# A change to a kernel

A Trainium2 kernel in raw Bass. Each change is traced through the code before it is run; then its result is given, and at the end why.

## The inputs

From the reference program:

~~~python
kernel_name = 'mk_xattn_ffn_d1_seqx_r4_3b887f'
~~~

The reference program's inputs, by name, type and shape:

~~~text
x: float32 [8, 512, 256]
ctx_1024: float32 [8, 1024, 256]
mask_BxS2_bf1: bool [8, 1024]
L0_xattn_Wq: float32 [1024, 256]
L0_xattn_Wkv: float32 [2048, 256]
L0_xattn_Wout: float32 [256, 1024]
L0_xattn_b_out: float32 [256]
L0_ffn_ln1_g: float32 [256]
L0_ffn_ln1_b: float32 [256]
L0_ffn_w1: float32 [1024, 256]
L0_ffn_b1: float32 [1024]
L0_ffn_ln2_g: float32 [1024]
L0_ffn_ln2_b: float32 [1024]
L0_ffn_w2: float32 [256, 1024]
L0_ffn_b2: float32 [256]
~~~

## The kernel

This version passes the check below. Parts that the changes do not touch are left out, as marked.

~~~python
from contextlib import ExitStack
import concourse.bass as bass
from concourse import mybir
ALU = mybir.AluOpType
ACT = mybir.ActivationFunctionType
F32 = mybir.dt.float32
F32R = mybir.dt.float32r
BF16 = mybir.dt.bfloat16
U8 = mybir.dt.uint8
P = 128
B, NQ, NKV, D = 8, 512, 1024, 256
HEADS, DH = 16, 64
QT = NQ // P
DC = D // P
QUAD = 4
PAIR = QUAD // 2
QUADS = HEADS // QUAD
STEPS = B * QUADS
SLOTS = QUAD * QT
KC = NKV // P
NH = NKV // 512
HID = 1024
HC = HID // P
EPS = 1e-5
MASKED = 3e38
LARGEST = 3.4e38
# ... lines 27 to 41 stand in the diff
HALVES = 2
CHUNKS = D // DH
KEYS = 256
TOKENS = NQ // HALVES
def step(at):
    return QUADS * at[0] + at[1]
def valid(at, dn):
    return not isinstance(at[0], int) or 0 <= step(at) + dn < STEPS
def wait(eng, sem, i, per, off):
    if isinstance(i, int) and per * i + off <= 0:
        return
    assert isinstance(i, int) or per + off > 0
    eng.wait_ge(sem, per * i + off)
def wait_batch(eng, sem, at, per, off):
    wait(eng, sem, at[0], per, off)
def wait_step(eng, sem, at, per, off):
    wait(eng, sem, at[0], per * QUADS, per * at[1] + off)
# ... lines 59 to 65 stand in the diff
    eng.sem_inc(passed, 1)
def at_lag(s, lag):
    x = (s - lag) % SLOTS
    return (s - lag) // SLOTS, x // QT, x % QT
def run_loop(eng, body):
    body((-1, QUADS - 1))
    for q in range(QUADS):
        body((0, q))
    with eng.Fori(1, B - 1) as b:
        for q in range(QUADS):
            body((b, q))
    for q in range(QUADS):
        body((B - 1, q))
    body((B, 0))
class Weights:
    def __init__(self, sb):
        self.t1, self.t2 = sb("t1", [P, DC, HID], F32R), sb("t2", [P, HC, D], F32R)
# ... lines 83 to 85 left out
def first_stage(nc, x, b_out, w1T, w2T, b1, n2, b2, weights, xnT, y, b1_kept):
    with ExitStack() as ctx:
        sb = lambda name, shape, dt=F32: ctx.enter_context(nc.sbuf_tensor(name, shape, dt))
        sem = lambda name: ctx.enter_context(nc.semaphore(name))
        rows, xn, yrow = sb("n_rows", [P, QT, D]), sb("n_xn", [P, QT, D]), sb("n_y", [P, QT, D])
        xnt = sb("n_xnt", [P, DC, NQ])
# ... lines 92 to 95 left out
        w1_raw, w2_raw = sb("w1_raw", [P, DC * HID]), sb("w2_raw", [P, HC * D])
# ... lines 97 to 101 left out
        ps = ctx.enter_context(nc.psum_tensor("n_ps", [P, DC, NQ], F32))
        sum_ps = ctx.enter_context(nc.psum_tensor("sum_ps", [P, 512], F32))
        n2_ps = ctx.enter_context(nc.psum_tensor("n2_ps", [P, 512], F32))
        loaded, bias_in, const, ident0 = sem("n_loaded"), sem("n_bias_in"), sem("n_const"), sem("n_ident0")
# ... lines 106 to 110 left out
        with nc.Block() as block:
            @block.sync
            def _(sp):
                sp.dma_start(rows[:], x[0].rearrange("(t p) d -> p t d", p=P)).then_inc(loaded, 16)
# ... lines 115 to 117 left out
                for dst, src in ((b1_raw, b1), (b2_row, b2)):
                    sp.dma_start(dst[:], src.unsqueeze(0).partition_broadcast(dst.shape[0])).then_inc(vec_in, 16)
# ... lines 120 to 122 left out
                for t in range(HALVES):
                    for h in range(HALVES):
                        first = 0 if h == t else DC
                        sp.dma_start(xnT[0, t, :, first:first + DC],
# ... lines 127 to 147 left out
            def _(pe):
# ... lines 149 to 154 left out
                for c in range(DC):
                    for t in range(QT):
                        last = pe.transpose(ps[:, c, t * P:(t + 1) * P], xn[:, t, c * P:(c + 1) * P], ident[:])
# ... lines 158 to 165 left out
            def _(act):
                for w, src, dst in ((1, w2_raw, below), (0, w1_raw, above)):
                    act.wait_ge(w_in[w], 16)
                    act.activation(dst[:], src[:], ACT.Abs, accum_out=abs_part[:, w:w + 1]).then_inc(absed, 1)
                act.wait_ge(const, 2)
                act.wait_ge(vec_in, 48)
                for c in range(HC):
                    last = act.activation(n2_cols[:, c], ones[:], ACT.Copy, scale=n2_sb[:, c:c + 1])
                last.then_inc(n2_ready, 1)
                act.wait_ge(turned, 1)
                act.activation(xnt[:], ps[:], ACT.Copy).then_inc(copied, 1)
            @block.vector
            def _(dve):
                dve.wait_ge(loaded, 16)
# ... lines 180 to 189 left out
                for t in range(QT):
                    last = dve.tensor_scalar(xn[:, t], rows[:, t], mv[:, t, 0:1], rstd[:, t:t + 1],
                                             ALU.subtract, ALU.mult)
# ... lines 193 to 199 left out
                then(dve.tensor_scalar(w_mean[:], sum_ps[:, 0:2], 1.0 / (HID * D), 1e-5, ALU.mult, ALU.max))
                then(dve.reciprocal(w_scale[:], w_mean[:]))
                then(dve.reciprocal(w_mean[:], w_scale[:]))
                for w, src, t in ((1, w2_raw, weights.t2), (0, w1_raw, weights.t1)):
                    scale = w_scale[:, w:w + 1]
                    then(dve.tensor_scalar(above[:], src[:], scale, 0.5, ALU.mult, ALU.is_gt))
                    then(dve.tensor_scalar(below[:], src[:], scale, -0.5, ALU.mult, ALU.is_lt))
                    dve.tensor_tensor(t[:].rearrange("p c n -> p (c n)"), above[:], below[:], ALU.subtract)\
# ... lines 208 to 210 left out
                then(dve.tensor_scalar(b1_scaled[:], b1_raw[:], w_scale[0:2, 0:1], None, ALU.mult))
                then(dve.tensor_copy(b1_hi[:], b1_scaled[:]))
                then(dve.tensor_tensor(b1_parts[:], b1_scaled[:], b1_hi[:].bitcast(F32), ALU.subtract))
# ... lines 214 to 216 left out
                dve.scalar_tensor_tensor(weights.shift_row[:], n2_ps[:, 0:D], w_mean[:, 1:2], b2_row[:],
                                         ALU.mult, ALU.add)
def attention_stage(nc, x, b_out, ctxT, mask, wq, wk, wv, wo, xnT, y):
    with ExitStack() as ctx:
        sb = lambda name, shape, dt=F32: ctx.enter_context(nc.sbuf_tensor(name, shape, dt))
        sem = lambda name: ctx.enter_context(nc.semaphore(name))
        raw_w, raw_in = sb("raw_w", [P, 2, 512]), sb("raw_in", [P, RAW, 512])
        ctx_hi, ctx_lo = (sb(f"ctx_{x}", [P, KC // HALVES, CHUNKS, P], F32R) for x in ("hi", "lo"))
        xn_hi, xn_lo = (sb(f"xn_{x}", [P, CHUNKS, TOKENS], F32R) for x in ("hi", "lo"))
        wq_hi, wq_lo = (sb(f"wq_{x}", [P, CHUNKS, QUAD * DH], F32R) for x in ("hi", "lo"))
        wk_hi, wk_lo = (sb(f"wk_{x}", [P, CHUNKS, QUAD * DH], F32R) for x in ("hi", "lo"))
        wv_hi, wv_lo = (sb(f"wv_{x}", [P, CHUNKS, QUAD * DH], F32R) for x in ("hi", "lo"))
        wo_hi, wo_lo = (sb(f"wo_{x}", [P, PAIR, D], F32R) for x in ("hi", "lo"))
        q_hi, q_lo = (sb(f"q_{x}", [P, PAIR, 2, NQ], F32R) for x in ("hi", "lo"))
        k_hi, k_lo = (sb(f"k_{x}", [P, QUAD, 512], F32R) for x in ("hi", "lo"))
# ... lines 232 to 234 left out
        unit_raw = sb("unit_raw", [P, 2, 512])
        u_half, u_raw = sb("u_half", [P, NQ]), sb("u_raw", [P, PAIR, NQ])
        u_hi, u_lo = (sb(f"u_{x}", [P, PAIR, NQ], F32R) for x in ("hi", "lo"))
# ... lines 238 to 240 left out
        low = sb("low", [P, SLOTS])
# ... lines 242 to 244 left out
        rowsum, rinv = sb("rowsum", [P, SLOTS]), sb("rinv", [P, SLOTS])
        ident = sb("ident", [P, P])
        s_ps = ctx.enter_context(nc.psum_tensor("s_ps", [P, 2, NH, 512], F32))
        t_ps = ctx.enter_context(nc.psum_tensor("t_ps", [P, 2, NQ], F32))
        m_ps = ctx.enter_context(nc.psum_tensor("m_ps", [P, HALVES, 512], F32))
        ident0, ident_ready = sem("ident0"), sem("ident_ready")
        bout_in, half_set, x_in = sem("bout_in"), sem("half_set"), sem("x_in")
        x_stat, x_aggr, x_vared, x_rstded = sem("x_stat"), sem("x_aggr"), sem("x_vared"), sem("x_rstded")
        x_normed, y_added = sem("x_normed"), sem("y_added")
        tile_stored = sem("tile_stored")
# ... lines 255 to 260 stand in the diff
        done = {k: sem(f"done_{k}") for k in PER_QUAD}
        freed = {k: sem(f"freed_{k}") for k in "kq"}
        o_copied, o_half = sem("o_copied"), sem("o_half")
        u_summed = sem("u_summed")
        scored, masked, exped = sem("scored"), sem("masked"), sem("exped")
        inverted, normed = sem("inverted"), sem("normed")
        turned, taken = sem("turned"), [sem("taken_act"), sem("taken_dve")]
        pv = sem("pv")
# ... lines 269 to 272 left out
        passed_dve, passed_pool, passed_sp = sem("passed_dve"), sem("passed_pool"), sem("passed_sp")
        passed_pe = sem("passed_pe")
        def unit_to_evacuate(s):
            if (s - 1) % SLOTS not in UNITS:
                return None
            kind, dn, m = UNITS[(s - 1) % SLOTS]
            return kind, dn + (s - 1) // SLOTS, m
# ... lines 280 to 285 left out
        block = ctx.enter_context(nc.Block())
        @block.sync
        def _(sp):
            def of_batch(b):
                return bass.ds(b, 1) if not isinstance(b, int) else slice(b, b + 1)
            def load_weights(at, kind, dn):
                if not valid(at, dn):
                    return
                if kind == "wq":
                    wait_step(sp, split["wv"], at, 2, 2 * dn)
                elif kind == "wk":
                    wait_step(sp, split["wo"], at, 2, 2 * dn - 2)
                elif kind == "wv":
                    wait_step(sp, split["wq"], at, 2, 2 * dn + 2)
                else:
                    if valid(at, 1):
                        wait_step(sp, split["wk"], at, 2, 4)
                    else:
                        wait_step(sp, split["wo"], at, 2, 0)
                w = {"wq": wq, "wk": wk, "wv": wv, "wo": wo}[kind]
                sp.dma_start(raw_w[:, WEIGHTS.index(kind) % 2], w[turn(at, dn)]).then_inc(loaded[kind], 16)
            def double_weights(at, kind):
                if not valid(at, 1):
                    return
                hi, lo = {"wq": (wq_hi, wq_lo), "wk": (wk_hi, wk_lo), "wv": (wv_hi, wv_lo)}[kind]
                wait_step(sp, split[kind], at, 2, 4)
                for w in (hi, lo):
                    for t in range(HALVES):
                        own, other = slice(t * DH, (t + 1) * DH), slice((1 - t) * DH, (2 - t) * DH)
                        if kind != "wk":
                            sp.dma_start(w[own, DC:CHUNKS].bitcast(F32), w[other, 0:DC].bitcast(F32))\
                                .then_inc(doubled[kind], 16)
                        else:
                            to = w[own, DC:CHUNKS].rearrange("p c (a h d) -> p c a h d", a=PAIR, h=2)
                            src = w[other, 0:DC].rearrange("p c (a h d) -> p c a h d", a=PAIR, h=2)
                            for h in range(2):
                                for c in range(DC):
# ... lines 323 to 336 stand in the diff
                stand_alone(sp, passed_sp)
                if kind == "ctx":
                    sp.dma_start(dst, ctxT[of_batch(b), :, m].rearrange("o p n -> p (o n)")).then_inc(piece_in[kind, m], 16)
                else:
                    src = xnT[of_batch(b), :, :, DC * m:DC * (m + 1)]
                    sp.dma_start(dst.rearrange("p (c n) -> p c n", c=DC), src.rearrange("o t p c n -> (o t p) c n"))\
                        .then_inc(piece_in[kind, m], 16)
            def load_tile(at):
                if valid(at, 1):
                    wait_step(sp, x_normed, at, 1, 1)
                    wait_step(sp, y_added, at, 1, 1)
                    stand_alone(sp, passed_sp)
                    n = (step(at) + X_AHEAD) % STEPS
                    rows = x.rearrange("b (t p) d -> (b t) p d", p=P)
                    src = rows[n:n + 1] if isinstance(n, int) else rows[bass.ds(n, 1)]
                    sp.dma_start(x_row[:], src.rearrange("o p d -> p (o d)")).then_inc(x_in, 16)
            def store_tile_of_y(at):
                if valid(at, 1):
                    b, t = at[0] + (at[1] + X_AHEAD) // QT, (at[1] + X_AHEAD) % QT
                    wait_step(sp, y_added, at, 1, 2)
                    stand_alone(sp, passed_sp)
                    sp.dma_start(y[of_batch(b), :, t].rearrange("o p d -> p (o d)"), y_row[:]).then_inc(tile_stored, 16)
            def store_tile_of_xn(at):
                if valid(at, 1):
                    b, tile = at[0] + (at[1] + X_AHEAD) // QT, (at[1] + X_AHEAD) % QT
                    t, cols = tile // HALVES, slice(tile % HALVES * P, (tile % HALVES + 1) * P)
                    wait_step(sp, done["x"], at, 1, 2)
                    stand_alone(sp, passed_sp)
                    for h in range(HALVES):
                        first = 0 if h == t else DC
                        sp.dma_start(xnT[of_batch(b), t, :, first:first + DC, cols].rearrange("o p c q -> p (o c) q"),
                                     x_t[h * DH:(h + 1) * DH].rearrange("p (c q) -> p c q", c=DC)).then_inc(tile_stored, 16)
            def double_queries(at, dn, m):
                if not valid(at, dn):
                    return
                wait_step(sp, done["q"], at, PAIR, PAIR * dn + m + 1)
# ... lines 373 to 376 left out
            def body(at):
                b, q = at
                for kind, m in TILES_IN[:RAW]:
                    load_tile_in(at, kind, m)
                load_weights(at, "wq", 1)
                load_tile(at)
                if q == 1:
                    if not (isinstance(b, int) and b == 0):
                        wait_step(sp, done["o"], at, 2, -2)
                        stand_alone(sp, passed_sp)
                        sp.dma_start(y[of_batch(b - 1)].rearrange("o p t d -> p (o t) d"), y_sb[:]).then_inc(y_stored, 16)
                        wait_batch(sp, y_stored, at, 16, 0)
                        stand_alone(sp, passed_sp)
                    sp.dma_start(y_sb[:], y[of_batch(b)].rearrange("o p t d -> p (o t) d")).then_inc(y_loaded, 16)
                if q == QUADS - 1 and valid(at, 1):
                    wait_batch(sp, bias_ready, at, 2, 2)
                    stand_alone(sp, passed_sp)
                    sp.dma_start(mask_raw[:], mask[b + 1:b + 2, :].partition_broadcast(P) if isinstance(b, int)
                                 else mask[bass.ds(b + 1, 1), :].partition_broadcast(P)).then_inc(mask_loaded, 16)
                load_weights(at, "wk", 1)
                if valid(at, 0):
                    double_queries(at, 0, 1)
                double_weights(at, "wq")
                for kind, m in TILES_IN[RAW:2 * RAW]:
                    load_tile_in(at, kind, m)
# ... lines 402 to 411 stand in the diff
            run_loop(sp, body)
            sp.wait_ge(done["o"], 2 * STEPS)
            sp.dma_start(y[B - 1], y_sb[:]).then_inc(y_stored, 16)
            sp.wait_ge(y_stored, 16 * B)
            sp.wait_ge(tile_stored, 16 * 3 * STEPS)
        def operands(job):
# ... lines 418 to 435 stand in the diff
            pool.wait_ge(ident0, 1)
            pool.affine_select(out=ident[:], in_=ident[:], compare_op=ALU.not_equal, fill=1.0, base=0,
                               pattern=[[-1, P]], channel_multiplier=1).then_inc(ident_ready, 1)
            pool.memset(half[:], -0.5).then_inc(half_set, 1)
            pool.wait_ge(half_set, 1)
            def before_split(at, kind, dn, m):
                if kind == "us":
                    wait_step(pool, u_ready, at, QUAD, QUAD * dn + 2 * (m + 1))
                    wait_step(pool, u_half_ready, at, QUAD, QUAD * dn + 2 * (m + 1))
# ... lines 445 to 476 stand in the diff
                        stand_alone(pool, passed_pool)
                        pool.tensor_scalar(mask_bias[:, 0], mask_raw[:], -MASKED, MASKED, ALU.mult,
                                           ALU.add).then_inc(bias_ready, 1)
                    if s == 2 and q == 0 and valid(at, 0):
                        wait_step(pool, masked, at, SLOTS, 0)
                        stand_alone(pool, passed_pool)
                        pool.tensor_scalar(mask_bias[:, 1], mask_raw[:], -MASKED, MASKED, ALU.mult,
                                           ALU.add).then_inc(bias_ready, 1)
                    dn, g, j = at_lag(s, 1)
                    if valid(at, dn):
                        t = QT * g + j
                        wait_step(pool, inverted, at, SLOTS, SLOTS * dn + t + 1)
                        tile = probs[:, t % (2 * QT)]
                        stand_alone(pool, passed_pool)
                        pool.tensor_scalar(tile, tile, rinv[:, t:t + 1], 1.0, ALU.mult, ALU.mult).then_inc(normed, 1)
                    todo = unit_to_evacuate(s)
                    if todo and todo[0] in "kq" and valid(at, todo[1]):
                        kind, dn, m = todo
                        wait_step(pool, unit_hi[kind], at, PER_QUAD[kind], PER_QUAD[kind] * dn + m + 1)
# ... lines 496 to 501 stand in the diff
                    if s == X_ADD and valid(at, 1):
                        if is_first(at):
                            pool.wait_ge(bout_in, 16)
                        wait_step(pool, tile_stored, at, 16 * 3, 16 * 3)
                        pool.tensor_tensor(y_row[:], x_row[:], bout[:], ALU.add).then_inc(y_added, 1)
            run_loop(pool, body)
        @block.tensor
        def _(pe):
            def in_halves(hi, lo, at_hi, at_lo, out, rows_in, rows_with, start, stop):
                for w, v in ((hi, at_hi), (hi, at_lo), (lo, at_hi)):
                    first, final = start and w is hi and v is at_hi, stop and w is lo
# ... lines 513 to 516 left out
            def project(kind, m):
                if kind == "k":
                    pair, sub = m // 2, m % 2
                    for c in range(CHUNKS):
                        last = in_halves(wk_hi, wk_lo, ctx_hi, ctx_lo,
                                         lambda t: m_ps[:, t, 0:KEYS].rearrange("p (a k) -> p a k", a=2),
                                         lambda w: w[:, c, pair * P:(pair + 1) * P],
                                         lambda v: v[:, 2 * sub:2 * sub + 2, c], c == 0, c == CHUNKS - 1)
                elif kind == "q":
                    for c in range(CHUNKS):
                        last = in_halves(wq_hi, wq_lo, xn_hi, xn_lo, lambda t: m_ps[:, t, 0:TOKENS],
                                         lambda w: w[:, c, m * P:(m + 1) * P], lambda v: v[:, c],
                                         c == 0, c == CHUNKS - 1)
                elif kind == "v":
                    for c in range(CHUNKS):
                        last = in_halves(ctx_hi, ctx_lo, wv_hi, wv_lo, lambda t: m_ps[:, t, 0:D],
                                         lambda w: w[:, m, c], lambda v: v[:, c], c == 0, c == CHUNKS - 1)
# ... lines 534 to 540 left out
            def transpose_slot(at, dn, g, j):
                for h in range(2):
                    wait_step(pe, taken[h], at, SLOTS, SLOTS * dn + QT * g + j)
                if j == 0:
                    wait_step(pe, normed, at, SLOTS, SLOTS * dn + QT * (g + 1))
                stand_alone(pe, passed_pe)
# ... lines 547 to 555 left out
            def score(at, s):
                g, j = s // QT, s % QT
                wait_step(pe, exped, at, SLOTS, s - 1)
                if j == 0:
                    if g % 2 == 0:
                        wait_step(pe, q_copied[g // 2], at, 64, 64)
                        wait_step(pe, done["k"], at, 4, g + 2)
# ... lines 563 to 570 left out
            def values(at, dn, g, turns):
                if g == 0:
                    wait_step(pe, done["v"], at, 4, 4 * dn + 4)
                if not turns:
                    for r in range(2):
                        wait_step(pe, taken[r], at, SLOTS, SLOTS * dn + QT * (g + 1))
                now = v_sb[:, turn(at, dn) % 2]
                for j in range(QT):
                    for r in range(2):
                        out = m_ps[r * DH:(r + 1) * DH, 0].rearrange("p (t h q) -> p t h q", t=QT, h=2)
                        chunk = pt[:, j, :, r * (NQ // 2):(r + 1) * (NQ // 2)].rearrange("p h (t q) -> p t h q", t=QT)
                        last = pe.matmul(out, now[:, g, 2 * j + r], chunk, start=j == 0, stop=j == QT - 1)
                    last.then_inc(pv, 1)
            def ready(at, kind, dn, m):
                if kind == "k":
                    if m == 0:
# ... lines 587 to 601 stand in the diff
            def taken_before(at, s):
                for back in range(1, SLOTS):
                    dn, slot = (s - back) // SLOTS, (s - back) % SLOTS
                    if slot == X_UNIT and valid(at, dn + 1):
                        wait_step(pe, done["x"], at, 1, dn + 2)
                    if at_lag(slot, PV_LAG)[2] == QT - 1 and valid(at, dn + at_lag(slot, PV_LAG)[0]):
                        for taken_half in (u_half_ready, u_ready):
                            wait_step(pe, taken_half, at, QUAD,
                                      QUAD * (dn + at_lag(slot, PV_LAG)[0]) + at_lag(slot, PV_LAG)[1] + 1)
                        return
                    if slot in UNITS and valid(at, dn + UNITS[slot][1]):
                        kind, ahead, m = UNITS[slot]
                        for gone in {"v": (done["v"],), "o": (o_copied, o_half)}.get(kind) or (freed[kind],):
                            wait_step(pe, gone, at, PER_QUAD[kind], PER_QUAD[kind] * (dn + ahead) + m + 1)
                        return
            def body(at):
                for s in range(SLOTS):
# ... lines 619 to 625 left out
                    if s in UNITS and valid(at, UNITS[s][1]):
# ... lines 627 to 629 left out
                        project(kind, m).then_inc(unit[kind], 1)
                    if jv == QT - 1:
                        taken_before(at, s)
                    if s == X_UNIT and valid(at, 1):
                        wait_step(pe, x_normed, at, 1, 2)
                        for c in range(DC):
                            last = pe.transpose(m_ps[:, 1, c * P:(c + 1) * P], x_n[:, c * P:(c + 1) * P], ident[:])
                        last.then_inc(unit["x"], 1)
# ... lines 638 to 642 left out
        def _(act):
            def evacuate(at, s, kind, dn, m):
                n = PER_QUAD[kind] * dn + m
                wait_step(act, unit[kind], at, PER_QUAD[kind], n + 1)
                if kind == "v":
                    if m == 0:
                        wait_step(act, pv, at, SLOTS, SLOTS * (dn - 1))
                    chunks = v_sb[:, turn(at, dn) % 2, :, m::KC // HALVES].rearrange("p g t d -> p t g d")
                    act.activation(chunks, m_ps[:, :, 0:D].rearrange("p t (g d) -> p t g d", g=QUAD), ACT.Copy)\
# ... lines 652 to 661 stand in the diff
                    act.activation(halves(unit_raw[:, place % 2]), m_ps[:, :, 0:KEYS], ACT.Copy,
                                   scale=1.0 if kind == "k" else -DH ** -0.5).then_inc(freed[kind], 1)
            def round_unit(at, s, kind, dn, m):
# ... lines 665 to 670 stand in the diff
                act.activation(pt[:, j, 0], t_ps[:, 0], ACT.Copy).then_inc(taken[0], 1)
            def body(at):
                for s in range(SLOTS):
                    du, gu, ju = at_lag(s, U_LAG)
                    if s == X_UNIT + 1 and valid(at, 1):
                        wait_step(act, unit["x"], at, 1, 2)
                        wait_step(act, tile_stored, at, 16 * 3, 16 * 3)
                        act.activation(x_t[:], m_ps[:, 1, 0:D], ACT.Copy).then_inc(done["x"], 1)
                    if ju == QT - 1 and valid(at, du):
                        wait_step(act, pv, at, SLOTS, SLOTS * du + QT * (gu + 1))
                        wait_step(act, u_summed, at, PAIR, PAIR * du + gu // 2)
                        own, other = (slice(0, DH), slice(DH, P)) if gu % 2 == 0 else (slice(DH, P), slice(0, DH))
                        act.activation(u_half[own], m_ps[other, 0], ACT.Copy).then_inc(u_half_ready, 1)
# ... lines 684 to 689 left out
                        take_chunk(at, dt, gt, jt)
                    de, ge, je = at_lag(s, 1)
                    if valid(at, de):
                        t = QT * ge + je
                        wait_step(act, masked, at, SLOTS, SLOTS * de + t + 1)
                        if je == 0:
                            wait_step(act, turned, at, SLOTS, SLOTS * de + QT * (ge - 1))
                        act.activation(probs[:, t % (2 * QT)], s_ps[:, t % 2], ACT.Exp, bias=low[:, t:t + 1],
# ... lines 698 to 703 stand in the diff
        @block.vector
        def _(dve):
            def add_output(at, s, dn, m, half):
                n = PER_QUAD["o"] * dn + m
                dst = y_sb[:, 2 * m:2 * m + 2].rearrange("p t d -> p (t d)")
                if half == 0:
                    wait_step(dve, unit["o"], at, 2, n + 1)
                    if m == 0:
                        wait_batch(dve, y_loaded, at, 16, 16 * ((at[1] + dn) // QUADS + 1))
                    dve.tensor_tensor(dst, m_ps[:, 0], dst, ALU.add).then_inc(o_half, 1)
                else:
                    wait_step(dve, o_half, at, 2, n + 1)
                    wait_step(dve, o_copied, at, 2, n + 1)
                    dve.tensor_tensor(dst, unit_raw[:, RING.index(UNITS[(s - 1) % SLOTS]) % 2], dst, ALU.add)\
                        .then_inc(done["o"], 1)
            def take_chunk(at, dn, g, j):
                wait_step(dve, turned, at, SLOTS, SLOTS * dn + QT * g + j + 1)
                wait_step(dve, pv, at, SLOTS, SLOTS * dn + QT * g + j - 3)
                dve.tensor_copy(pt[:, j, 1], t_ps[:, 1]).then_inc(taken[1], 1)
            def body(at):
                for s in range(SLOTS):
                    for kind, dn, m in JOBS.get(s, []) if is_first(at) else ():
                        if has_job(at, kind, dn):
                            src, hi, lo = operands((kind, dn, m))
                            wait_split(dve, at, kind, dn, 2 * m + 1)
                            dve.tensor_tensor(lo, src, hi.bitcast(F32), ALU.subtract).then_inc(split[kind], 1)
                    du, gu, ju = at_lag(s, U_LAG)
                    if ju == QT - 1 and valid(at, du):
                        own = slice(0, DH) if gu % 2 == 0 else slice(DH, P)
                        wait_split(dve, at, "us", du - 1, 2 * (gu // 2 + 1))
                        wait_step(dve, pv, at, SLOTS, SLOTS * du + QT * (gu + 1))
# ... lines 735 to 742 left out
                    if valid(at, 0):
                        wait_step(dve, scored, at, SLOTS, s + 1)
                        if s == 0 and at[1] % 2 == 0:
                            wait_batch(dve, bias_ready, at, 2, 1 + at[1] // 2)
                        stand_alone(dve, passed_dve)
                        tile = s_ps[:, s % 2]
                        bias = mask_bias[:, at[1] // 2].rearrange("p (h k) -> p h k", h=NH)
                        dve.tensor_tensor_reduce(out=tile, in0=tile, in1=bias, scale=1.0, scalar=LARGEST,
                                                 op0=ALU.add, op1=ALU.min,
                                                 accum_out=low[:, s:s + 1]).then_inc(masked, 1)
                    de, ge, je = at_lag(s, 1)
                    if valid(at, de):
# ... lines 755 to 760 stand in the diff
                        add_output(at, s, *todo[1:], 1)
                    if s == X_STATS and valid(at, 1):
                        wait_step(dve, x_in, at, 16, 32)
                        dve.bn_stats(x_stats[:], x_row[:]).then_inc(x_stat, 1)
                    if s == X_MEAN and valid(at, 1):
                        wait_step(dve, x_stat, at, 1, 2)
                        stand_alone(dve, passed_dve)
                        dve.bn_aggr(x_mv[:], x_stats[:]).then_inc(x_aggr, 1)
# ... lines 769 to 771 left out
                    if s == X_NORM and valid(at, 1):
                        wait_step(dve, unit["x"], at, 1, 1)
                        wait_step(dve, x_rstded, at, 1, 2)
                        dve.tensor_scalar(x_n[:], x_row[:], x_mv[:, 0:1], x_rstd[:, 0:1],
                                          ALU.subtract, ALU.mult).then_inc(x_normed, 1)
# ... lines 777 to 782 left out
def feedforward_stage(nc, g1, n1, g2, weights, b1_kept, y, out):
    with ExitStack() as ctx:
        sb = lambda name, shape, dt=F32: ctx.enter_context(nc.sbuf_tensor(name, shape, dt))
        sem = lambda name: ctx.enter_context(nc.semaphore(name))
        t1, t2, shift_row = weights.t1, weights.t2, weights.shift_row
        ident, half = sb("ident_f", [P, P]), sb("half_f", [P, QT])
        g1_sb, n1_sb, g2_row = sb("g1_sb", [P, DC]), sb("n1_sb", [P, DC]), sb("g2_row", [P, HID])
        y_in, yb = sb("y_in", [P, 2, QT, D]), sb("yb", [P, 2, QT, D])
        z, hn, ht = sb("z", [P, 2, D]), sb("hn", [P, 2, D]), sb("ht", [P, 2, DC, P])
        ht_hi, ht_lo = sb("ht_hi", [P, 2, DC, P], F32R), sb("ht_lo", [P, 2, DC, P], F32R)
# ... lines 793 to 799 left out
        f_ps = ctx.enter_context(nc.psum_tensor("f_ps", [P, 2, HID], F32))
        g_ps = ctx.enter_context(nc.psum_tensor("g_ps", [P, HC, P], F32))
        h_ps = ctx.enter_context(nc.psum_tensor("h_ps", [P, 512], F32))
        o_ps = ctx.enter_context(nc.psum_tensor("o_ps", [P, 512], F32))
# ... lines 804 to 818 left out
        def loop(eng, body):
            body(-1)
            body(0)
            with eng.Fori(1, PAIRS - 1) as i:
# ... lines 823 to 825 left out
        block = ctx.enter_context(nc.Block())
        @block.sync
        def _(sp):
            for u in range(2):
                sp.sem_inc(out_stored[u], 16)
            def body(i):
                for n in (1, 2):
                    b = 2 * i + n
                    if not isinstance(i, int) or 0 <= b < B:
                        wait(sp, z_ready, i, TILES, QT * (n - 1))
                        wait(sp, yb_ready, i, TILES, QT * (n - 1))
                        src = y[b:b + 1] if isinstance(i, int) else y[bass.ds(b, 1)]
                        sp.dma_start(y_in[:, n % 2], src.rearrange("o p t d -> p (o t) d")).then_inc(y_in_s[n % 2], 16)
# ... lines 839 to 846 left out
            for dst, src in ((g1_sb, g1), (n1_sb, n1), (g2_row, g2.unsqueeze(0).partition_broadcast(P))):
                sp.dma_start(dst[:], src).then_inc(vec_in, 16)
# ... lines 849 to 857 left out
        def _(pool):
# ... lines 859 to 864 left out
            def body(i):
                for s in range(TILES):
                    if tile_ok(i, s, NORM_LAG):
# ... lines 868 to 873 left out
                        pool.tensor_tensor(gm[:, r], gn[:, r], g2_row[:], ALU.mult).then_inc(gm_ready, 1)
# ... lines 875 to 877 left out
                    if tile_ok(i, s, -PARTS_LEAD):
                        x = s + PARTS_LEAD
                        wait(pool, h_hi, i, TILES, x + 1)
                        pool.tensor_tensor(ht_lo[:, x % 2], ht[:, x % 2], ht_hi[:, x % 2].bitcast(F32),
                                           ALU.subtract).then_inc(h_lo, 1)
# ... lines 883 to 890 left out
        def _(pe):
            pe.wait_ge(const, 2)
            pe.wait_ge(b1_in, 16)
            def body(i):
                for s in range(TILES):
# ... lines 896 to 902 left out
                    if tile_ok(i, s, -H_LEAD):
# ... lines 904 to 906 left out
                        for c in range(DC):
                            last = pe.transpose(h_ps[:, c * P:(c + 1) * P], hn[:, x % 2, c * P:(c + 1) * P], ident[:])
                        last.then_inc(h_turned, 1)
                    if tile_ok(i, s, 0):
                        wait(pe, h_lo, i, TILES, s + 1)
                        wait(pe, gelued, i, TILES, s - 1)
                        for c in range(DC):
# ... lines 914 to 932 left out
        def _(act):
            def body(i):
                for s in range(TILES):
# ... lines 936 to 942 left out
                    if tile_ok(i, s, TURN_LAG):
# ... lines 944 to 947 left out
                        act.activation(gt_hi[:, r], g_ps[:], ACT.Copy).then_inc(g_hi, 1)
                    if tile_ok(i, s, -H_LEAD):
# ... lines 950 to 954 left out
                        for c in range(DC):
# ... lines 956 to 965 left out
        def _(dve):
            dve.memset(mv[:], 1.0).then_inc(mv_set, 1)
            dve.wait_ge(mv_set, 1)
            def normalize(dst, rows, s, kind):
                q = (s - 1) % 2
                return dve.tensor_scalar(dst, rows, mv[:, q, kind, 0:1], rstd[:, q, kind:kind + 1],
                                         ALU.subtract, ALU.mult)
            def body(i):
                for s in range(TILES):
                    q = s % 2
                    if tile_ok(i, s, OUT_LAG):
# ... lines 977 to 982 left out
                        dve.scalar_tensor_tensor(out_sb[:, u, t], o_ps[:, 0:D], weights.scale[:, 1:2], yb[:, u, t],
                                                 ALU.mult, ALU.add).then_inc(out_ready, 1)
# ... lines 985 to 999 left out
                    if stats_ok(i, s):
# ... lines 1001 to 1015 left out
                        stand_alone(dve, passed)
# ... lines 1017 to 1025 left out
                    if tile_ok(i, s, TURN_LAG):
                        r = (s - TURN_LAG) % 2
                        wait(dve, g_hi, i, TILES, s - TURN_LAG + 1)
                        dve.tensor_tensor(gt_lo[:, r], g_ps[:], gt_hi[:, r].bitcast(F32),
                                          ALU.subtract).then_inc(g_lo, 1)
                    if tile_ok(i, s, STATS_LAG):
                        r = (s - STATS_LAG) % 2
                        wait(dve, rstded, i, TILES, stats_done(s))
                        dve.scalar_tensor_tensor(gbias[:, r:r + 1], mv[:, q, 0, 0:1], -1.0, rstd[:, q, 0:1],
                                                 ALU.mult, ALU.mult).then_inc(gbiased, 1)
            loop(dve, body)
def build(nc, x, ctxT, mask, wq, wk, wv, wo, b_out, g1, n1, w1T, b1, g2, n2, w2T, b2, out):
    xnT = nc.dram_tensor("xn_scratch", (B + 1, HALVES, DH, CHUNKS, TOKENS), F32, kind="Internal").ap()
    b1_kept = nc.dram_tensor("b1_scratch", (2, HID), F32, kind="Internal").ap()
    y = nc.dram_tensor("y_scratch", (B + 1, P, QT, D), F32, kind="Internal").ap()
    with ExitStack() as ctx:
        weights = Weights(lambda name, shape, dt=F32: ctx.enter_context(nc.sbuf_tensor(name, shape, dt)))
        first_stage(nc, x, b_out, w1T, w2T, b1, n2, b2, weights, xnT, y, b1_kept)
        attention_stage(nc, x, b_out, ctxT, mask, wq, wk, wv, wo, xnT, y)
        feedforward_stage(nc, g1, n1, g2, weights, b1_kept, y, out)
def lay_out(inputs):
    import numpy as np
    get = {k: np.asarray(v) for k, v in inputs.items()}
    inner = HEADS * DH
    cols = QUAD * DH
    def quads(w):
        return np.ascontiguousarray(w.reshape(QUADS, cols, DC, P).transpose(0, 3, 2, 1)).reshape(QUADS, P, DC * cols)
    def swapped_above(w):
        heads = quads(w).reshape(QUADS, HALVES, DH, DC, PAIR, 2, DH).copy()
        heads[:, 1] = heads[:, 1, :, :, :, ::-1]
        return heads.reshape(QUADS, P, DC * cols)
# ... lines 1057 to 1059 left out
    wkv = get["L0_xattn_Wkv"]
    return {
        "x": get["x"],
        "ctxT": own_first(get["ctx_1024"].reshape(B, HALVES, KC // HALVES, P, DC, HALVES, DH))
                  .transpose(0, 1, 5, 2, 4, 3).reshape(B, P, KC // HALVES, CHUNKS * P),
        "mask": get["mask_BxS2_bf1"],
        "wq": quads(get["L0_xattn_Wq"]),
        "wk": swapped_above(wkv[:inner]),
        "wv": quads(wkv[inner:]),
        "wo": np.ascontiguousarray(get["L0_xattn_Wout"].reshape(D, QUADS, PAIR, 2 * DH).transpose(1, 3, 2, 0))
                .reshape(QUADS, P, PAIR * D),
        "b_out": get["L0_xattn_b_out"],
        "g1": np.ascontiguousarray(get["L0_ffn_ln1_g"].reshape(DC, P).T),
        "n1": np.ascontiguousarray(get["L0_ffn_ln1_b"].reshape(DC, P).T),
        "w1T": np.ascontiguousarray(get["L0_ffn_w1"].reshape(HID, DC, P).transpose(2, 1, 0)).reshape(P, DC * HID),
        "b1": get["L0_ffn_b1"],
        "g2": get["L0_ffn_ln2_g"],
        "n2": np.ascontiguousarray(get["L0_ffn_ln2_b"].reshape(HC, P).T),
        "w2T": np.ascontiguousarray(get["L0_ffn_w2"].reshape(D, HC, P).transpose(2, 1, 0)).reshape(P, HC * D),
        "b2": get["L0_ffn_b2"],
# ... lines 1080 to 1094 left out
~~~

## The check

Each version is built for the chip and then run in the instruction-level simulator with its race detector on. The run must end, and the outputs must be finite and agree with the reference within bounds. A version can fail by a data race, a semaphore race, a deadlock, NaN or inf, wrong values, a read of memory that it has not written, or a refusal by the build. The simulator fills memory that was never written with NaN and refuses most reads of bytes that still belong to an earlier tile.

## Change 1, to the kernel above

~~~diff
--- before.py
+++ after.py
@@ -27,15 +27,16 @@
 T_LAG, PV_LAG, U_LAG = 6, 7, 8
 X_STATS, X_MEAN, X_VAR, X_ADD, X_NORM = 0, 1, 3, 4, 4
 UNITS = {0: ("v", 0, 1), 1: ("q", 0, 1), 3: ("k", 0, 2), 4: ("k", 0, 3), 5: ("v", 0, 2), 7: ("v", 0, 3),
-         8: ("q", 1, 0), 9: ("o", -1, 0), 11: ("k", 1, 0), 12: ("o", -1, 1), 13: ("k", 1, 1), 15: ("v", 1, 0)}
+         8: ("q", 1, 0), 9: ("k", 1, 0), 11: ("o", -1, 0), 12: ("o", -1, 1), 13: ("k", 1, 1), 15: ("v", 1, 0)}
 X_UNIT = 6
 RING = [UNITS[s] for s in range(SLOTS) if s in UNITS and UNITS[s][0] != "v"]
 PER_QUAD = {"k": 4, "q": 2, "v": 4, "o": 2, "x": 1}
 X_AHEAD = QT + 1
-JOBS = {0: [("us", -1, 0)], 2: [("wq", 1, 0)], 3: [("xn", 1, 0)], 4: [("xn", 1, 1)], 5: [("wk", 1, 0)],
-        8: [("us", -1, 1)], 9: [("ctx", 1, 0)], 10: [("ctx", 1, 1), ("wv", 1, 0)], 11: [("ctx", 1, 2)],
-        12: [("ctx", 1, 3)], 15: [("wo", 0, 0)]}
-PIECES = {"wo": 1, "wk": 1, "ctx": 4, "wq": 1, "xn": 2, "wv": 1, "us": 2}
+JOBS = {0: [("us", -1, 0)], 2: [("wq", 1, 0)], 5: [("wk", 1, 0)], 8: [("us", -1, 1)], 10: [("wv", 1, 0)],
+        15: [("wo", 0, 0)]}
+TILE_SPLITS = {2: [("xn", 0), ("xn", 1)], 6: [("ctx", 0), ("ctx", 1)], 10: [("ctx", 2), ("ctx", 3)]}
+PIECES = {"wo": 1, "wk": 1, "wq": 1, "wv": 1, "us": 2}
+TILES_OF = {"xn": 2, "ctx": 4}
 WEIGHTS = ("wq", "wk", "wv", "wo")
 TILES_IN = [("xn", 0), ("xn", 1), ("ctx", 0), ("ctx", 1), ("ctx", 2), ("ctx", 3)]
 RAW = 2
@@ -59,7 +60,9 @@
 def turn(at, dn):
     return (at[1] + dn) % QUADS
 def has_job(at, kind, dn):
-    return valid(at, dn) and (kind not in ("xn", "ctx") or turn(at, dn) == 0)
+    return valid(at, dn)
+def takes_tiles(at):
+    return at[1] == QUADS - 1 and valid(at, 1)
 def is_first(at):
     return isinstance(at[0], int) and at[0] < 0
 def stand_alone(eng, passed):
@@ -255,6 +258,8 @@
         loaded = {w: sem(f"loaded_{w}") for w in WEIGHTS}
         piece_in = {(kind, m): sem(f"in_{kind}{m}") for kind, m in TILES_IN}
         split = {k: sem(f"split_{k}") for k in PIECES}
+        tile_hi = {k: sem(f"tile_hi_{k}") for k in TILES_OF}
+        tile_split = {k: sem(f"tile_split_{k}") for k in TILES_OF}
         doubled = {w: sem(f"doubled_{w}") for w in ("wq", "wk", "wv")}
         unit = {k: sem(f"unit_{k}") for k in PER_QUAD}
         unit_hi = {k: sem(f"unit_hi_{k}") for k in "kq"}
@@ -323,14 +328,13 @@
                                     sp.dma_start(to[:, c, :, h].bitcast(F32), src[:, c, :, 1 - h].bitcast(F32))\
                                         .then_inc(doubled[kind], 16)
             def load_tile_in(at, kind, m):
-                if not has_job(at, kind, 1):
+                if not takes_tiles(at):
                     return
                 b, p = at[0] + 1, TILES_IN.index((kind, m))
                 user = (p - RAW) % len(TILES_IN)
                 before, m0 = TILES_IN[user]
-                count = 2 * (m0 + 1)
-                wait_batch(sp, split[before], at, 2 * PIECES[before],
-                           count + (2 * PIECES[before] if p >= RAW else 0))
+                wait_batch(sp, tile_split[before], at, TILES_OF[before],
+                           m0 + 1 + (TILES_OF[before] if p >= RAW else 0))
                 dst = raw_in[:, p % RAW]
                 if kind == "xn" and m == 0:
                     wait_step(sp, tile_stored, at, 16 * 3, 16 * 3)
@@ -402,10 +406,10 @@
                 load_weights(at, "wv", 1)
                 double_weights(at, "wk")
                 store_tile_of_y(at)
+                for kind, m in TILES_IN[2 * RAW:]:
+                    load_tile_in(at, kind, m)
                 store_tile_of_xn(at)
                 double_queries(at, 1, 0)
-                for kind, m in TILES_IN[2 * RAW:]:
-                    load_tile_in(at, kind, m)
                 load_weights(at, "wo", 0)
                 double_weights(at, "wv")
             sp.dma_start(bout[:], b_out.unsqueeze(0).partition_broadcast(P)).then_inc(bout_in, 16)
@@ -418,18 +422,17 @@
             kind, _, m = job
             if kind == "us":
                 return u_raw[:, m], u_hi[:, m], u_lo[:, m]
-            if kind in ("ctx", "xn"):
-                src = raw_in[:, TILES_IN.index((kind, m)) % RAW]
-                if kind == "ctx":
-                    return src.rearrange("p (c n) -> p c n", c=CHUNKS), ctx_hi[:, m], ctx_lo[:, m]
-                return src.rearrange("p (c n) -> p c n", c=DC), xn_hi[:, DC * m:DC * (m + 1)], xn_lo[:, DC * m:DC * (m + 1)]
             hi, lo = {"wq": (wq_hi, wq_lo), "wk": (wk_hi, wk_lo), "wv": (wv_hi, wv_lo), "wo": (wo_hi, wo_lo)}[kind]
             return raw_w[:, WEIGHTS.index(kind) % 2].rearrange("p (c n) -> p c n", c=DC), hi[:, 0:DC], lo[:, 0:DC]
+        def tile_operands(kind, m):
+            src = raw_in[:, TILES_IN.index((kind, m)) % RAW]
+            if kind == "ctx":
+                return src.rearrange("p (c n) -> p c n", c=CHUNKS), ctx_hi[:, m], ctx_lo[:, m]
+            return src.rearrange("p (c n) -> p c n", c=DC), xn_hi[:, DC * m:DC * (m + 1)], xn_lo[:, DC * m:DC * (m + 1)]
         def wait_split(eng, at, kind, dn, count):
-            if kind in ("ctx", "xn"):
-                wait_batch(eng, split[kind], at, 2 * PIECES[kind], count + 2 * PIECES[kind] * ((at[1] + dn) // QUADS))
-            else:
-                wait_step(eng, split[kind], at, 2 * PIECES[kind], count + 2 * PIECES[kind] * dn)
+            wait_step(eng, split[kind], at, 2 * PIECES[kind], count + 2 * PIECES[kind] * dn)
+        def wait_tiles(eng, at, kind, dn, count):
+            wait_batch(eng, tile_split[kind], at, TILES_OF[kind], count + TILES_OF[kind] * ((at[1] + dn) // QUADS))
         @block.gpsimd
         def _(pool):
             pool.memset(ident[:], 0.0).then_inc(ident0, 1)
@@ -445,32 +448,18 @@
                     pool.tensor_tensor(u_raw[:, m], u_raw[:, m], u_half[:], ALU.add).then_inc(u_summed, 1)
                     wait_step(pool, u_summed, at, PAIR, PAIR * dn + m + 1)
                     return
-                if kind in ("ctx", "xn"):
-                    wait_batch(pool, piece_in[kind, m], at, 16, 16 * ((at[1] + dn) // QUADS + 1))
-                else:
-                    wait_step(pool, loaded[kind], at, 16, 16 * (dn + 1))
+                wait_step(pool, loaded[kind], at, 16, 16 * (dn + 1))
                 if kind == "wo":
                     wait_step(pool, unit["o"], at, 2, 2 * dn)
-                if kind == "wk" or (kind == "ctx" and m == 0):
+                if kind == "wk":
                     wait_step(pool, unit["k"], at, 4, 4 * dn)
-                if kind == "wq" or (kind == "xn" and m == 0):
+                if kind == "wq":
                     wait_step(pool, unit["q"], at, 2, 2 * dn)
-                if kind == "wv" or (kind == "ctx" and m == 0):
+                if kind == "wv":
                     wait_step(pool, unit["v"], at, 4, 4 * dn)
             def body(at):
                 b, q = at
                 for s in range(SLOTS):
-                    jobs = [j for j in JOBS.get(s, []) if has_job(at, j[0], j[1])]
-                    for kind, dn, m in jobs:
-                        before_split(at, kind, dn, m)
-                        src, hi, lo = operands((kind, dn, m))
-                        if is_first(at):
-                            wait_split(pool, at, kind, dn, 2 * m)
-                        stand_alone(pool, passed_pool)
-                        pool.tensor_scalar(hi, src, 1.0, 1.0, ALU.mult, ALU.mult).then_inc(split[kind], 1)
-                        if not is_first(at):
-                            wait_split(pool, at, kind, dn, 2 * m + 1)
-                            pool.tensor_tensor(lo, src, hi.bitcast(F32), ALU.subtract).then_inc(split[kind], 1)
                     if s == 12 and q == QUADS - 1 and valid(at, 1):
                         wait_batch(pool, mask_loaded, at, 16, 32)
                         wait_step(pool, masked, at, SLOTS, 0)
@@ -496,6 +485,17 @@
                         pool.tensor_tensor(halves(part(kind, m, k_lo, q_lo)), halves(unit_raw[:, RING.index(UNITS[(s - 1) % SLOTS]) % 2]),
                                            halves(part(kind, m, k_hi, q_hi)).bitcast(F32), ALU.subtract)\
                             .then_inc(done[kind], 1)
+                    jobs = [j for j in JOBS.get(s, []) if has_job(at, j[0], j[1])]
+                    for kind, dn, m in jobs:
+                        before_split(at, kind, dn, m)
+                        src, hi, lo = operands((kind, dn, m))
+                        if is_first(at):
+                            wait_split(pool, at, kind, dn, 2 * m)
+                        stand_alone(pool, passed_pool)
+                        pool.tensor_scalar(hi, src, 1.0, 1.0, ALU.mult, ALU.mult).then_inc(split[kind], 1)
+                        if not is_first(at):
+                            wait_split(pool, at, kind, dn, 2 * m + 1)
+                            pool.tensor_tensor(lo, src, hi.bitcast(F32), ALU.subtract).then_inc(split[kind], 1)
                     if s == X_VAR and valid(at, 1):
                         wait_step(pool, x_vared, at, 1, 2)
                         pool.tensor_tensor(x_rstd[:], x_var[:], half[:], ALU.pow).then_inc(x_rstded, 1)
@@ -587,15 +587,15 @@
                         wait_split(pe, at, "wk", dn, 2)
                         wait_step(pe, doubled["wk"], at, 256, 256 * dn + 256)
                     if m < 2:
-                        wait_split(pe, at, "ctx", dn, 4 * (m + 1))
+                        wait_tiles(pe, at, "ctx", dn, 2 * (m + 1))
                 elif kind == "q" and m == 0:
                     wait_split(pe, at, "wq", dn, 2)
                     wait_step(pe, doubled["wq"], at, 64, 64 * dn + 64)
-                    wait_split(pe, at, "xn", dn, 4)
+                    wait_tiles(pe, at, "xn", dn, 2)
                 elif kind == "v" and m == 0:
                     wait_split(pe, at, "wv", dn, 2)
                     wait_step(pe, doubled["wv"], at, 64, 64 * dn + 64)
-                    wait_split(pe, at, "ctx", dn, 2)
+                    wait_tiles(pe, at, "ctx", dn, 1)
                 elif kind == "o" and m == 0:
                     wait_split(pe, at, "wo", dn, 2)
                     wait_split(pe, at, "us", dn, 4)
@@ -652,10 +652,12 @@
                         .then_inc(done["v"], 1)
                     return
                 place = RING.index(UNITS[(s - 1) % SLOTS])
-                kind0, ahead, m0 = RING[place - 2]
-                ahead += (s - 1) // SLOTS - (1 if place < 2 else 0)
-                if valid(at, ahead):
-                    wait_step(act, done[kind0], at, PER_QUAD[kind0], PER_QUAD[kind0] * ahead + m0 + 1)
+                for back in range(2, len(RING), 2):
+                    kind0, ahead, m0 = RING[place - back]
+                    ahead += (s - 1) // SLOTS - (1 if place < back else 0)
+                    if valid(at, ahead):
+                        wait_step(act, done[kind0], at, PER_QUAD[kind0], PER_QUAD[kind0] * ahead + m0 + 1)
+                        break
                 if kind == "o":
                     act.activation(unit_raw[:, place % 2], m_ps[:, 1], ACT.Copy).then_inc(o_copied, 1)
                 else:
@@ -665,6 +667,15 @@
                 wait_step(act, freed[kind], at, PER_QUAD[kind], PER_QUAD[kind] * dn + m + 1)
                 act.activation(part(kind, m, k_hi, q_hi), halves(unit_raw[:, RING.index(UNITS[(s - 1) % SLOTS]) % 2]),
                                ACT.Copy).then_inc(unit_hi[kind], 1)
+            def round_tile(at, kind, m):
+                wait_batch(act, piece_in[kind, m], at, 16, 32)
+                if kind == "xn":
+                    wait_step(act, unit["q"], at, 2, 2)
+                else:
+                    wait_step(act, unit["k"], at, 4, 4 if m >= DC else 3)
+                    wait_step(act, unit["v"], at, 4, m + 1)
+                src, hi, lo = tile_operands(kind, m)
+                act.activation(hi, src, ACT.Copy).then_inc(tile_hi[kind], 1)
             def take_chunk(at, dn, g, j):
                 wait_step(act, turned, at, SLOTS, SLOTS * dn + QT * g + j + 1)
                 wait_step(act, pv, at, SLOTS, SLOTS * dn + QT * g + j - 3)
@@ -698,6 +709,8 @@
                                        scale=-1.0, accum_out=rowsum[:, t:t + 1]).then_inc(exped, 1)
                     if todo and todo[0] in "kq" and valid(at, todo[1]):
                         round_unit(at, s, *todo)
+                    for kind, m in TILE_SPLITS.get(s, []) if takes_tiles(at) else ():
+                        round_tile(at, kind, m)
                     if burst and valid(at, dt):
                         take_chunk(at, dt, gt, jt)
             run_loop(act, body)
@@ -755,6 +768,10 @@
                         t = QT * ge + je
                         wait_step(dve, exped, at, SLOTS, SLOTS * de + t + 1)
                         dve.reciprocal(rinv[:, t:t + 1], rowsum[:, t:t + 1]).then_inc(inverted, 1)
+                    for kind, m in TILE_SPLITS.get(s, []) if takes_tiles(at) else ():
+                        src, hi, lo = tile_operands(kind, m)
+                        wait_batch(dve, tile_hi[kind], at, TILES_OF[kind], TILES_OF[kind] + m + 1)
+                        dve.tensor_tensor(lo, src, hi.bitcast(F32), ALU.subtract).then_inc(tile_split[kind], 1)
                     if burst and valid(at, dt):
                         take_chunk(at, dt, gt, jt)
                     if todo and todo[0] == "o" and valid(at, todo[1]):
~~~

### Trace

1. The hunks in order.
- UNITS: `("k", 1, 0)` goes to slot 9 and `("o", -1, 0)` to slot 11, so RING and the `unit_raw` parities change. JOBS loses xn and ctx; TILE_SPLITS and TILES_OF are new.
- `has_job` is simplified; `takes_tiles` is new.
- New semaphores `tile_hi` and `tile_split`.
- `load_tile_in` waits `tile_split`.
- SP loads ctx2 and ctx3 before `store_tile_of_xn`.
- `tile_operands` and `wait_tiles` are new.
- Pool loses the tile splits; its jobs move after the k/q evacuation.
- PE waits tiles through `wait_tiles`.
- ACT searches further back for the last `unit_raw` user and gains `round_tile`.
- DVE writes the tile `lo`.

2. Which steps take tiles? The old test was `turn(at, dn) == 0` with dn=1, so at[1]==3 and `valid(at, 1)`. `takes_tiles` is the same set: (-1,3), (b,3), but not (7,3), where step 31+1 is invalid. SP, ACT and DVE all use it, so the counts match.

3. Counts of `tile_split`. DVE alone increments it: 2 per batch for xn, 4 for ctx.
- SP, p=0 (xn0): user=(0-2)%6=4, ctx2, waits 4b+3. At b=-1 that is -1, skipped; at b=0 it is 3, ctx2 of batch 0.
- p=2 (ctx0): user xn0, waits 2b+1+2; at b=-1, 1.
- p=4 (ctx2): user ctx0, waits 4b+5; at b=-1, 1.
- PE, q at dn=1 from (b,3): 2b+2+2, both xn tiles of batch b+1. From (b,0): 2b+2, already met.
- k m=0 waits two ctx tiles, m=1 four, v m=0 one. Later v tiles follow k m=1 in PE order.

4. Does `raw_in` get overwritten while ACT still reads it? SP waits only DVE's `tile_split`, but DVE first waits `tile_hi` at TILES_OF+m+1 (+per·b), at b=-1 m+1, which ACT posts when its read completes. ACT itself waits `piece_in` 16b+32, at b=-1 16, which is the full DMA count. Both reads precede the reload.

5. Does `round_tile` overwrite operands PE still reads?
- xn: `unit["q"]` 2n+2. q of step n is m=0 at slot 8 of n-1 and m=1 at slot 1 of n, so every reader is done.
- ctx0/1: `unit["k"]` 4n+3, which is m=2 (slot 3), sub 0, chunks `0:2`. The unit at slot 4 has sub 1 and reads chunks `2:4` only. `unit["v"]` 4n+m+1 covers v_m, the only v unit reading `w[:, m, c]`.
- ctx2/3: k 4n+4 and v m+1.
At n=-1 every value is at most 0 and is skipped. DVE's `lo` write inherits all this through `tile_hi`. The increment sits on the last matmul, and the Trainium skill's TensorE page says matmuls complete in program order.

6. Legality. ACT Copy goes from SBUF F32 [P,2,256] or [P,4,128] into F32R slices of the same shape. DVE subtracts two SBUF operands starting at partition 0, which cannot form the differing-quadrant pair that the skill's VectorE page warns of. `round_unit` already rounds with Copy to the same kind of destination.

7. Does k m=0 at slot 9 overwrite keys in use? ACT's `round_unit` now runs at slot 10. Before it in the same slot, exp t=9 waits `masked` 16n+10, hence scores 0 to 9 are complete. Pair 0 keys serve g=0,1, slots 0 to 7: the wait `done["k"]`, g+2, at even g shows that g=0 needs only two k units. The body of `part` is left out, but this wait fixes the pairing. `k_lo` follows through `unit_hi`.

8. RING is now q01, k02, k03, q10, k10, o0, o1, k11 (places 0 to 7). Buffer = place%2; o0 takes 1, o1 takes 0.
- Step -1: q10 finds nothing earlier; k11 skips invalid o0, waits done q = 1.
- Step 0: q01 goes back to o1 of step -2 (invalid), then k10 with ahead 0: done k 1.
- Middle: k11 waits done o 2(n-1)+1, q01 waits done o 2(n-2)+2; both match the increments of the previous turns.
- Step 31: o0 skips q10 and lands on k02; o1 skips k10 and lands on k03. Both are the true last users.
- Step 32: all of back 2, 4, 6 is invalid, yet o0 and o1 of step 31 used these buffers. Is DVE's read finished? `add_output` half 1 ran in DVE slots 12 and 13 of step 31; ACT's exp of t=15, at slot 0 of step 32, waits `masked` from DVE slot 15. VectorE is strict FIFO by the skill's PSUM page, so that completion follows those reads.

9. PSUM `m_ps` around the moved units. Slot 9 k: back 1 is q, waits `freed["q"]`. Slot 10 PV waits `freed["k"]` at 4(n+1)+1. Slot 11 o0 finds PV at slot 10, waiting `u_half_ready` and `u_ready`. Slot 12 o1 finds o0: `o_copied` and `o_half`. Slot 13 k finds o1. `taken_before` reads UNITS, so it follows the move. The call for units lies in lines left out, and its search is generic.

10. Deadlock in SP order at q=3. xn0/1 load on old ctx splits and `tile_stored` of earlier steps. ACT slot 2 rounds, DVE slot 2 posts. SP then needs `done["q"]` and `split["wq"]` from Pool slot 2; ACT's `round_unit` precedes `round_tile` in slot 2, so Pool is not stuck. ctx0/1 load; ACT slot 6 rounds them. SP then needs `split["wk"]` (Pool slot 5) and `y_added` (Pool slot 4), then `tile_split` ctx from slot 6, and issues ctx2/3 before the wait on `done["x"]` from ACT slot 7. ACT slot 10 therefore gets its data. Every dependency points to an earlier slot.

11. First body: Pool's wq, wk, wv `hi` wait on SP loads, DVE's `lo` at slots 2, 5, 10 waits Pool. The DVE tile work at slots 2, 6, 10 waits ACT, which depends on SP as above. `bout` is loaded before `run_loop`. No cycle.

12. Pool's reordered jobs. Slot 8 "us" now follows the norm of t=7, which needs only DVE's reciprocal. o0 at slot 11 waits `split["us"]` 4n, met by that job. ACT slot 3 waits `u_summed` 2(n-1)+1 from Pool slot 0. Slot 10's wv follows k10's evacuation, whose `unit_hi` precedes `round_tile` in ACT slot 10. PE slot 15 waits the doubled wv afterwards. These waits point backwards too.

13. y. o0's add moves to DVE slot 12; SP's store at q=1 waits `done["o"]` 2n-2, at (b,1) 8b, all earlier o halves. DVE then waits `y_loaded` 16(b+1) for m=0. Unchanged in count.

14. Weighing. No failing place was found. The riskiest new access is ACT overwriting `ctx_hi` in slot 6 while PE still works on step n; `wait_step(act, unit["k"], at, 4, 4 if m >= DC else 3)` with the v wait closes it. Remaining doubt lies in the omitted evacuation order and step 32's `unit_raw` reuse. A pass is expected.

Verdict before the run: it passes the check (chance of passing: 83 in 100).

### Result

The version passed the check. It also gave the right result on a Trainium2 chip.

## Why change 1 passed

A near version failed with a data race:

~~~text
RaceCondition: Single-core race (core 0)
WRITE(unit_raw) without proper synchronization with prior op READ(unit_raw) which is Pool instruction #47, but this WRITE is only synchronized with Pool instructions through #45.
Prior Instruction I-1185 :  PL TensorTensor wait:S[unit_hi_q]>=3 out=[dt.float32r@q_lo_set:[[2048, 128], [1, 512]]] in=[dt.float32@unit_raw_set+512:[[1024, 128], [1, 512]], dt.float32@q_hi_set:[[2048, 128], [1, 512]]] op=AluOpType.subtract  update:S[done_q]++1
[cut]
~~~

From that version to this one:

~~~diff
--- before.py
+++ after.py
@@ -653,8 +653,10 @@
                     return
                 place = RING.index(UNITS[(s - 1) % SLOTS])
-                kind0, ahead, m0 = RING[place - 2]
-                ahead += (s - 1) // SLOTS - (1 if place < 2 else 0)
-                if valid(at, ahead):
-                    wait_step(act, done[kind0], at, PER_QUAD[kind0], PER_QUAD[kind0] * ahead + m0 + 1)
+                for back in range(2, len(RING), 2):
+                    kind0, ahead, m0 = RING[place - back]
+                    ahead += (s - 1) // SLOTS - (1 if place < back else 0)
+                    if valid(at, ahead):
+                        wait_step(act, done[kind0], at, PER_QUAD[kind0], PER_QUAD[kind0] * ahead + m0 + 1)
+                        break
                 if kind == "o":
                     act.activation(unit_raw[:, place % 2], m_ps[:, 1], ACT.Copy).then_inc(o_copied, 1)
~~~

The easiest place to break was reuse of the two `unit_raw` buffers. With `("k", 1, 0)` moved to slot 9 and `("o", -1, 0)` to slot 11, RING runs q01, k02, k03, q10, k10, o0, o1, k11. Odd places share buffer 1, so k11's predecessor two places back is o0.

At step 0, o0 belongs to step -1 and is invalid. The near version looked only at `RING[place - 2]`, so k11 took no wait. The real last reader is Pool's subtract for q10. The message shows it: input `unit_raw_set+512` (buffer 1), output at the start of `q_lo` (m=0), and `S[unit_hi_q]>=3`, which is 2·0 + 2·1 + 0 + 1 for step 0. The writer is not named; it is likely k11's `act.activation(halves(unit_raw[:, place % 2]), ...)` at slot 14.

`for back in range(2, len(RING), 2):` passes over the invalid o0 to q10 and waits `done["q"]` at 3, the increment of that very subtract. Before the move, k11's predecessor was k10, valid at step 0, so one step back was enough.

The rule, from the message and the code: a write must be synchronized with the last unit that actually ran in that buffer, here by a wait on it or, as at step 32, on later work that follows its reads.

The trace in hindsight. The forecast was right, and step 8 decided it: "k11 skips invalid o0, waits done q = 1" is the right mechanism, worked at step -1. It gives no count for k11 at step 0, which is 3, the case in the message; its middle form, "done o 2(n-1)+1", starts only at n=1.

Step 10 is false in "Every dependency points to an earlier slot": DVE's slot 2 wait on `tile_hi` is met by ACT in the same slot 2. The order still has no cycle there. Step 12's "These waits point backwards too" has the same slip: Pool's slot 10 wait on `unit_hi` for k10 is met by ACT in the same slot 10.

Step 14 ranks `ctx_hi` as riskiest; the near version broke in `unit_raw`. The pass settles, for the simulator, its doubts about evacuation order and step 32. Steps 7 and 9 rested partly on left-out lines.

To carry over. When units sharing alternating buffers are reordered, find for each write the last unit that really ran in that buffer, including the first and last steps, where the nearest ring entry may be invalid and its wait skipped.
